# A change to a kernel

A Trainium2 kernel in raw Bass. Each change is traced through the code before it is run; then its result is given, and at the end why.

## The inputs

The reference program's inputs, by name, type and shape:

~~~text
L0_attn_feat_patch: float32 [2, 2048, 256]
L0_attn_ln_w: float32 [256]
L0_attn_ln_b: float32 [256]
L0_attn_in_proj_W: float32 [96, 256]
L0_attn_conv_w: float32 [96, 1, 3]
L0_attn_conv_b: float32 [96]
L0_attn_x_proj_W: float32 [38, 96]
L0_attn_dt_proj_W: float32 [96, 6]
L0_attn_dt_proj_b: float32 [96]
L0_attn_A_log: float32 [96, 16]
L0_attn_D_param: float32 [96]
L0_attn_out_proj_W: float32 [256, 96]
L0_ffn_router_w: float32 [8, 256]
L0_ffn_gate_up_proj: float32 [8, 256, 1024]
L0_ffn_down_proj: float32 [8, 512, 256]
L0_ffn_shared_gate_w: float32 [256, 512]
L0_ffn_shared_up_w: float32 [256, 512]
L0_ffn_shared_down_w: float32 [512, 256]
L0_c: float32 [2, 256]
L0_wmod: float32 [256, 1536]
~~~

## The kernel

This version passes the check below. Parts that the changes do not touch are left out, as marked.

~~~python
import concourse.bass as bass
from concourse import mybir
from contextlib import ExitStack
F32 = mybir.dt.float32
BF16 = mybir.dt.bfloat16
I32 = mybir.dt.int32
ALU = mybir.AluOpType
ACT = mybir.ActivationFunctionType
AX = mybir.AxisListType
P = 128
B, L, D = 2, 2048, 256
DI, NS, RK = 96, 16, 6
E, FF = 8, 512
KD, KF = D // P, FF // P
CH = 512
NC = L // CH
TPC = CH // P
U = B * TPC
# ... lines 19 to 22 left out
NTILE = NA + NB
RT = NT + E - 1
SR = 3 * B * NS
# ... lines 26 to 32 left out
CONV, SILU, SPLIT, ABS, LOG_IN, LOG, STEP, STEP_U = 0, 1, 4, 16, 17, 18, 19, 20
# ... lines 34 to 36 left out
PRO_SLOTS = STEP_U + 1
# ... lines 38 to 40 left out
SA, CA, GA, SB, CB, GB = range(6)
class Chain:
# ... lines 43 to 49 left out
    def wait(self, n=None):
        self.eng.wait_ge(self.sem, self.off + (self.n if n is None else n))
        if self.met is not None:
            self.eng.sem_inc(self.met, 1)
    def link(self, ins):
        self.inc(ins)
        self.wait()
    def loop(self, base, it, per):
        self.off, self.n = base + it * per, 0
    def end(self, base, per, times):
        assert self.n == per, ("steps of the loop", self.n, per)
        self.off, self.n = 0, base + per * times
def flat(ap):
    return ap.rearrange("p a n -> p (a n)")
def adaln_block(nc, x, lnw, lnb, inW, convw, convb, xW, dtW, dtb, alog, dpar, outW, rW, guW, dnW,
                sgW, suW, sdW, cond, wmod, consts, selc, out):
    ctx = ExitStack()
    with ctx:
# ... lines 68 to 73 left out
        R = sb("R", [P, NT, D])
# ... lines 75 to 80 left out
        MODB = sb("MODB", [P, B, 3, D])
# ... lines 82 to 90 left out
        tmp = sb("tmp", [P, 2, D])
        yb = sb("yb", [P, 2, D])
        h2s = sb("h2s", [P, 2, D])
# ... lines 94 to 118 left out
        MODA = carve(B, 3, D)
        winT = carve(3, KD, P)
        wxBT, wxCT = carve(2, SR), carve(2, SR)
        wxDT = carve(2, B * RK)
        wdtT = carve(2, P)
        woutT = carve(3, D)
        par = carve(2, 6)
        Apar = carve(NTILE)
# ... lines 127 to 135 left out
        BsCs = carve(NC * CH).bitcast(BF16).rearrange("p (m a c) -> p m a c", m=NC, a=2)
        cv = carve(2, CH)
        bc = carve(2, CH)
        vz = carve(2, CH)
        et = carve(2, CH)
        dr = carve(CH)
# ... lines 142 to 156 left out
        cB = carve(KD, B, P)
        assert at[0] <= E * EW
        HF = H[:, TPC:NT // B, :].rearrange("p t d -> p (t d)")
        inR = HF[:, 0:3 * D].rearrange("p (k d) -> p k d", k=3)
        xR = HF[:, 768:768 + 6 * P].rearrange("p (m x d) -> p m x d", m=3, x=2)
        dtR = HF[:, 1536:1536 + 2 * B * RK].rearrange("p (x r) -> p x r", x=2)
        outR = HF[:, 1600:1600 + 3 * KD * P].rearrange("p (k m d) -> p k m d", k=KD, m=3)
# ... lines 164 to 170 stand in the diff
                 "rv3 sq3 nm3 n3 h2 h3 ht htv gu sgs a atp atv y3 r3 lgc "
                 "oh rk pos s1 xr scd xt0 xt1 ht5 htv5 gu5 sg5 a5 at5 atv5 y5 yb5 ysd0 ysd1 fin od").split() + [f"gt{i}" for i in range(GS)] + "pi pv mx gg atl htl atl5 htl5 st00 st01 st10 st11 st20 st21 wh wlg wld wsh wsl spl rld".split()
        S = {n: sem("s_" + n) for n in names}
        WM = H[:, NT - KD * 3 * 2:NT, :].rearrange("p (k t) d -> p k (t d)", k=KD)
        SELF = WR[:, base_dyn:base_dyn + NTILE * P]
        block = ctx.enter_context(nc.Block())
        def tok(c, u):
            if u < 0:
                c, u = c - 1, u + U
            return (u // TPC) * (NT // B) + c * TPC + u % TPC
        def batch(u):
            return u % U // TPC
        def Rt(c, u):
            return flat(R[:, bass.ds(tok(c, u), 1), :])
        def Ht(c, u):
            return flat(H[:, bass.ds(tok(c, u), 1), :])
        def uu(c, X):
            return XIN[:, X, bass.ds(c * CH, CH)]
        def dl(c, X):
            return flat(H[:, bass.ds(c * TPC + X * TPC // 2, TPC // 2), :])
        def ww(c, X):
            return flat(H[:, bass.ds(NT // B + c * TPC + X * TPC // 2, TPC // 2), :])
        SLOT = [R[:, b * NT // B:b * NT // B + 2 * TPC, :].rearrange("p t d -> p (t d)") for b in range(B)]
        spill = [nc.dram_tensor(f"spill{b}", [P, 2 * TPC * D], F32, kind="Internal").ap() for b in range(B)]
# ... lines 195 to 202 left out
        def landed(e, part):
            return S[f"st{STAGE[e]}{part}"], 16 * STAGE[:e + 1].count(STAGE[e])
        def wgu(W, k, half):
            return W[:, k * 2 * FF + half * FF:k * 2 * FF + (half + 1) * FF]
        def wdn(W, k):
            return W[:, KD * 2 * FF + k * D:KD * 2 * FF + (k + 1) * D]
        SMALL = [0]
# ... lines 210 to 218 stand in the diff
                return None
            return u
        def reused(c, i):
            return not isinstance(c, int) or c >= 1 or i >= 2
        def scanned(c):
            return not isinstance(c, int) or c < NC
        def expert_at(c, j):
            e, r = divmod(j - EXPERTS_FROM, EXPERTS_EVERY)
            return e if isinstance(c, int) and c == NC and r == 0 and 0 <= e < E else None
# ... lines 228 to 233 left out
        def there(f, u):
            return not isinstance(f, int) or 0 <= f * U + u < NT
        @block.sync
        def _(sp):
            def small(dst, src):
                sp.dma_start(dst, src).then_inc(S["sm"], 16)
# ... lines 240 to 243 left out
            sp.dma_start(CST[:, :], consts).then_inc(S["cst"], 16)
            sp.dma_start(SELF[0:SR, :], selc).then_inc(S["cst"], 16)
            sp.dma_start(WM, wmod.rearrange("(k p) n -> p k n", p=P)).then_inc(S["wm"], 16)
            for k in range(KD):
                for b in range(B):
                    sp.dma_start(cT[:, k, b:b + 1], cond[b, k * P:(k + 1) * P].rearrange("(p a) -> p a", a=1)) \
                        .then_inc(S["wm"], 16)
            sp.wait_ge(S["z0"], 1)
# ... lines 252 to 255 left out
            for m in range(2):
                r0 = RK + m * NS
                for rep in range(3):
                    q = rep * B * NS
                    small(xR[q:q + NS, m, 0, 0:DI], xW[r0:r0 + NS, :])
                    small(xR[q + NS:q + 2 * NS, m, 0, DI:P], xW[r0:r0 + NS, 0:D1A])
                    small(xR[q + NS:q + 2 * NS, m, 1, 0:D1B], xW[r0:r0 + NS, D1A:DI])
            small(xR[0:RK, 2, 0, 0:DI], xW[0:RK, :])
            small(xR[RK:2 * RK, 2, 0, DI:P], xW[0:RK, 0:D1A])
            small(xR[RK:2 * RK, 2, 1, 0:D1B], xW[0:RK, D1A:DI])
            small(dtR[0:DI, 0, 0:RK], dtW)
            small(dtR[DI:P, 0, RK:2 * RK], dtW[0:D1A, :])
            small(dtR[0:D1B, 1, RK:2 * RK], dtW[D1A:DI, :])
            small(dtR[D1B:P, 1, RK:2 * RK], dtW[D1A:DI, :])
# ... lines 270 to 289 left out
            small(Apar[0:DI, 0:NA], alog)
            small(Apar[DI:P, 0:NA], alog[0:D1A, :])
            small(Apar[0:D1B, NA:NTILE], alog[D1A:DI, 0:NB])
            small(Apar[D1B:P, NA:NTILE], alog[D1A:DI, NB:NS])
            for t in range(RT):
                sp.dma_start(xs[t * P:(t + 1) * P, :], zero[:, :]).then_inc(S["xsz"], 16)
            sp.wait_ge(S["xev"], 2 * NC)
            for k in range(KD):
                sp.dma_start(wgu(STG, k, 0), sgW[k * P:(k + 1) * P, :]).then_inc(S["ws"], 16)
                sp.dma_start(wgu(STG, k, 1), suW[k * P:(k + 1) * P, :]).then_inc(S["ws"], 16)
            sp.dma_start(STG[:, KD * 2 * FF:EW].rearrange("p (k n) -> p k n", k=KF),
                         sdW.rearrange("(k p) n -> p k n", p=P)).then_inc(S["ws"], 16)
# ... lines 302 to 306 left out
            sp.wait_ge(S["st"], NC * NTILE)
# ... lines 308 to 322 left out
            def load(t, slot):
                sp.dma_start(tmp[:, slot, :], xs[bass.ds(t * P, P), :]).then_inc(S[f"xt{slot}"], 16)
            def store(t, slot):
                sp.wait_ge(S["yb5"], t + 1)
                sp.dma_start(ys[bass.ds(t * P, P), :], yb[:, slot, :]).then_inc(S[f"ysd{slot}"], 16)
# ... lines 328 to 331 left out
            with sp.Fori(0, (RT - 5) // 2) as k:
                for s in range(2):
                    sp.wait_ge(S["ht5"], k * 2 + (4 + s))
                    load(k * 2 + (5 + s), (5 + s) % 2)
                    store(k * 2 + s, s)
            for t in range(RT - 5, RT):
                store(t, t % 2)
        @block.gpsimd
        def _(gp):
            ch = Chain(gp, S["pch"])
# ... lines 342 to 348 stand in the diff
                    gp.sem_inc(S["holdp"], 1)
# ... lines 350 to 356 stand in the diff
                if a not in (0, 1):
                    return
                q, T_ = B * NS, nc.gpsimd
                if k >= 5 and c is not None:
                    gp.wait_ge(S["st"], c * NTILE + j + 1)
                    gp.sem_inc(S["holdp"], 1)
                src, dst = bc[0:SR, a, :], flat(BsCs[0:SR, bass.ds(n, 1), a, :])
                if k == 0:
                    gp.wait_ge(S["pv"], n * ITEMS + 1 + a)
                    gp.sem_inc(S["holdp"], 1)
                    ch.link(T_.tensor_copy(mid[0:SR, :], src))
                elif k == 1:
                    ch.link(T_.tensor_copy(dst, mid[0:SR, :]))
                elif k == 2:
                    ch.link(T_.tensor_tensor(spl[0:SR, 0, :], src, mid[0:SR, :], ALU.subtract))
                elif k == 3:
                    ch.link(T_.tensor_copy(mid[0:SR, :], spl[0:SR, 0, :]))
                elif k == 4:
                    ch.link(T_.tensor_tensor(spl[0:SR, 1, :], spl[0:SR, 0, :], mid[0:SR, :], ALU.subtract))
                elif k == 5:
                    ch.link(T_.tensor_copy(flat(BsCs[q:2 * q, bass.ds(n, 1), a, :]), mid[q:2 * q, :]))
                else:
                    T_.tensor_copy(flat(BsCs[2 * q:3 * q, bass.ds(n, 1), a, :]), spl[2 * q:3 * q, 1, :]) \
                        .then_inc(S["bs"], 1)
                    gp.wait_ge(S["bs"], n * 2 + a + 1)
                    gp.sem_inc(S["holdp"], 1)
            def scan_tile(c, i):
                gp.wait_ge(S["sc"], c * NTILE + i + 1)
                gp.wait_ge(S["cs"], c * NTILE + i + 1)
                if reused(c, i):
                    gp.wait_ge(S["y"], c * NTILE + i - 1)
                nc.gpsimd.tensor_tensor(g[:, i % 2, :], hs[:, i % 2, :], cs[:, i % 2, :], ALU.mult) \
                    .then_inc(S["g"], 1)
                nc.gpsimd.tensor_copy(state[:, i:i + 1], hs[:, i % 2, CH - 1:CH]).then_inc(S["st"], 1)
            def ffn_input(f, u):
                q = f * U
                gp.wait_ge(S["n3"], q + u + 1)
                gp.sem_inc(S["holdp"], 1)
                ch.link(nc.gpsimd.tensor_tensor(Ht(f, u), Ht(f, u), MODB[:, batch(u), CB - 3, :], ALU.mult))
                if there(f, u - 2):
                    gp.wait_ge(S["ht"], q + u - 1)
                    gp.sem_inc(S["holdp"], 1)
                nc.gpsimd.tensor_tensor(h2s[:, u % 2, :], Ht(f, u), MODB[:, batch(u), SB - 3, :], ALU.add) \
                    .then_inc(S["h2"], 1)
                gp.wait_ge(S["h2"], q + u + 1)
                gp.sem_inc(S["holdp"], 1)
                nc.gpsimd.tensor_tensor(Ht(f, u), Ht(f, u), MODB[:, batch(u), SB - 3, :], ALU.add) \
                    .then_inc(S["h3"], 1)
            def slot(c, n, j):
                if scanned(c):
                    scan_tile(c, j)
                if n is not None:
                    pro_slot(c, n, j)
                if (u := tile_at(c - 1, j, IN_T - 2)) is not None:
                    ffn_input(c - 1, u)
                if (e := expert_at(c, j)) is not None:
                    gp.wait_ge(S["wh"], 2 * e + 1)
                    if e >= E - 2:
                        gp.wait_ge(S["wld"], E - 2)
# ... lines 416 to 422 stand in the diff
            with gp.Fori(2, NC - 1) as c:
                ch.loop(b0, c - 2, per)
                walk(slot, c, c + 1)
            ch.end(b0, per, NC - 3)
            walk(slot, NC - 1, None)
            walk(slot, NC, None, LAST_SLOTS)
            gp.wait_ge(S["pos"], 1)
            gp.wait_ge(S["xsz"], 16 * RT)
            for t in range(NT):
                gp.wait_ge(S["xr"], t + 1)
                gp.indirect_dma_start(out=xs[:, :], out_offset=bass.IndirectOffsetOnAxis(ap=posi[:, t:t + 1], axis=0),
                                      in_=H[:, t, :], in_offset=None).then_inc(S["scd"], 16)
            gp.wait_ge(S["ysd0"], 16 * ((RT + 1) // 2))
            gp.wait_ge(S["ysd1"], 16 * (RT // 2))
            for t in range(NT):
                if t >= GS:
                    gp.wait_ge(S[f"gt{t % GS}"], 16 * (t // GS))
                gp.indirect_dma_start(out=H[:, t, :], out_offset=None, in_=ys[:, :],
# ... lines 441 to 443 left out
        def _(act):
            act.wait_ge(S["wm"], 16 * 5)
            nc.scalar.activation(scT[:, :, :], cT[:, :, :], ACT.Silu).then_inc(S["a0"], 1)
# ... lines 447 to 449 left out
            def normed(c, nms):
                act.wait_ge(S[nms], c + 1)
                act.sem_inc(S["holda"], 1)
            def normalise_x(c):
                act.wait_ge(S["nm1"], c * 2 + 2)
                act.sem_inc(S["holda"], 1)
                for u in range(U):
                    nc.scalar.activation(Ht(c, u), Rt(c, u), ACT.Identity, bias=nm[:, 0, u:u + 1],
                                         scale=rs[:, 0, u:u + 1]).then_inc(S["n1"], 1)
            def normalise_h(c):
                root(c, 1, "rv2", "sq2")
                normed(c, "nm2")
                for u in range(U):
                    nc.scalar.activation(z[:, u, :], Ht(c, u), ACT.Identity, bias=nm[:, 1, u:u + 1],
                                         scale=rs[:, 1, u:u + 1]).then_inc(S["z1"], 1)
            def front(c):
                normalise_h(c)
                for b in range(B):
                    act.wait_ge(S["zt"], c * U + (b + 1) * TPC)
                    nc.scalar.activation(flat(zT[:, b, :, :]), flat(PS[:, KD * b:KD * b + KD, :]), ACT.Copy) \
                        .then_inc(S["zev"], 1)
                if not isinstance(c, int) or c + 2 < NC:
                    normalise_x(c + 2)
                act.wait_ge(S["xin"], c + 1)
                act.sem_inc(S["holda"], 1)
                for X in range(2):
                    nc.scalar.activation(XIN[:, X, bass.ds(c * CH + 1, CH)], PS[:, 4 + X, :], ACT.Identity,
                                         bias=bia[:, X:X + 1]).then_inc(S["xev"], 1)
            act.wait_ge(S["rv1"], 1)
            nc.scalar.activation(rsx[:, :], rsx[:, :], ACT.Sqrt).then_inc(S["sq1"], 1)
            normalise_x(0)
            act.wait_ge(S["sm"], SMALL[0])
            nc.scalar.activation(Apar[:, :], Apar[:, :], ACT.Exp).then_inc(S["a0"], 1)
            act.wait_ge(S["m0"], 1)
            act.wait_ge(S["t0"], 1)
            normalise_x(1)
            act.wait_ge(S["m1"], 1)
# ... lines 487 to 493 stand in the diff
                        act.wait_ge(S["cv"], n * 2 + X + 1)
                        act.sem_inc(S["holda"], 1)
                        nc.scalar.activation(uu(n, X), cv[:, X, :], ACT.Silu, bias=par[:, X, 3:4]).then_inc(S["u"], 1)
# ... lines 497 to 507 stand in the diff
                    for X in range(2):
                        nc.scalar.activation(et[:, X, :], vz[:, X, :], ACT.Abs).then_inc(S["ab"], 1)
                    for X in range(2):
                        act.wait_ge(S["ab"], n * 2 + X + 1)
                        nc.scalar.activation(et[:, X, :], et[:, X, :], ACT.Exp, scale=-1.0).then_inc(S["ex"], 1)
                if j == LOG:
                    for X in range(2):
                        act.wait_ge(S["wl"], n * 2 + X + 1)
                        nc.scalar.activation(cv[:, X, :], cv[:, X, :], ACT.Ln).then_inc(S["sp"], 1)
            def scan_tile(c, i):
# ... lines 518 to 522 left out
                act.sem_inc(S["holda"], 1)
                nc.scalar.activation(dA[:, i % 2, :], dl(c, X), ACT.Exp, scale=Apar[:, i:i + 1]) \
# ... lines 525 to 528 left out
                nc.scalar.activation(cs[:, i % 2, :], PS[:, 2, :], ACT.Copy).then_inc(S["cs"], 1)
            def rows_in(f, u):
                nc.scalar.activation(Ht(f, u), Rt(f, u), ACT.Identity, bias=nm[:, 0, u % U:u % U + 1],
                                     scale=rs[:, 0, u % U:u % U + 1]).then_inc(S["n3"], 1)
            def ffn_slot(f, j):
                q = f * U
                if (u := tile_at(f, j, HID_HI)) is not None:
                    act.wait_ge(S["atp"], q + u + 1)
                    nc.scalar.activation(flat(aT[:, u % 2, 0, :, :]), PS[:, 6, :], ACT.Copy).then_inc(S["atv"], 1)
                if (u := tile_at(f, j, IN_HI)) is not None:
                    act.wait_ge(S["ht"], q + u + 1)
                    nc.scalar.activation(flat(hT[:, u % 2, 0, :, :]), PS[:, 6, 0:D], ACT.Copy).then_inc(S["htv"], 1)
                if (u := tile_at(f, j, TANH)) is not None:
# ... lines 542 to 549 left out
                if (u := tile_at(f, j, IN_T - 4)) is not None and not 0 <= u < 2:
                    rows_in(f, u)
            def high_parts(hi, src, n, half):
                nc.scalar.activation(hi, src, ACT.Copy, scale=0.5 if half else 1.0).then_inc(S[n], 1)
# ... lines 554 to 557 left out
                for m, (lo, n) in enumerate(((0, KD * 2 * FF), (KD * 2 * FF, KF * D))):
                    act.wait_ge(*landed(e, m))
                    high_parts(WRh[:, e * EW + lo:e * EW + lo + n], raw(e)[m][:, 0:n], "wh", m == 1)
            def slot(c, n, j):
                if scanned(c):
                    scan_tile(c, j)
                if n is not None:
                    pro_slot(c, n, j)
# ... lines 566 to 575 stand in the diff
            with act.Fori(2, NC - 1) as c:
                walk(slot, c, c + 1)
            walk(slot, NC - 1, None)
            walk(slot, NC, None, LAST_SLOTS)
            act.wait_ge(S["s1"], 1)
            nc.scalar.activation(S1[:, :], S1[:, :], ACT.Sigmoid).then_inc(S["a0"], 1)
            act.wait_ge(S["a0"], 3)
            act.wait_ge(S["h3"], NT)
            for t in range(NT):
                nc.scalar.activation(H[:, t, :], H[:, t, :], ACT.Copy, scale=S1[:, t:t + 1]).then_inc(S["xr"], 1)
            def step5(s, par_):
                if not isinstance(s, int) or s < RT:
                    act.wait_ge(S["ht5"], s + 1)
                    nc.scalar.activation(flat(hT[:, par_, 0, :, :]), PS[:, 2, 0:D], ACT.Copy).then_inc(S["htv5"], 1)
                if not isinstance(s, int) or 1 <= s <= RT:
# ... lines 591 to 593 left out
                if not isinstance(s, int) or 2 <= s <= RT + 1:
                    act.wait_ge(S["at5"], s - 1)
                    nc.scalar.activation(flat(aT[:, par_, 0, :, :]), PS[:, 6, :], ACT.Copy).then_inc(S["atv5"], 1)
            for s in range(3):
                step5(s, s % 2)
            with act.Fori(0, (RT - 3) // 2) as k:
# ... lines 600 to 609 left out
        def _(v):
# ... lines 611 to 616 left out
            ch.link(V.memset(par[:, :, :], 0.0))
            V.memset(zero[:, :], 0.0).then_inc(S["z0"], 1)
# ... lines 619 to 622 left out
            v.wait_ge(S["a0"], 1)
            V.tensor_copy(cB[:, :, :, :], scT[:, :, :].unsqueeze(3).to_broadcast([P, KD, B, P])).then_inc(S["b0"], 1)
# ... lines 625 to 630 left out
            v.wait_ge(S["cst"], 32)
# ... lines 632 to 651 left out
            def modulate(c):
# ... lines 653 to 656 left out
                for u in range(U):
                    ch.wait(n0 + u + 1)
                    V.tensor_tensor(Ht(c, u), Ht(c, u), MODA[:, u // TPC, SA, :], ALU.add).then_inc(S["h1"], 1)
            def stats_h(c):
                if not isinstance(c, int) or c >= 1:
                    v.wait_ge(S["z1"], c * U)
                v.wait_ge(S["h1"], c * U + U)
                if ch.met is not None:
                    v.sem_inc(S["holdv"], 1)
                stats(Ht, 1, c, "rv2")
            def front(c):
                mean_term(1, c, "sq2", "nm2")
                if not isinstance(c, int) or c + 1 < NC:
                    modulate(c + 1)
                if not isinstance(c, int) or c + 2 < NC:
                    norm_in(c + 2)
                if not isinstance(c, int) or c + 1 < NC:
                    stats_h(c + 1)
            norm_in(0)
            v.wait_ge(S["m0"], 1)
            for b in range(B):
                for j in range(3):
                    for hf in range(2):
                        m = 2 * j + hf
                        dst = (MODA if m < 3 else MODB)[:, b, m % 3, :]
                        src = PS[:, 3 * b + j, hf * D:(hf + 1) * D]
                        if m in (CA, CB):
                            ch.inc(V.tensor_scalar(dst, src, 1.0, None, ALU.add))
# ... lines 685 to 687 left out
            v.sem_inc(S["mev"], 1)
# ... lines 689 to 694 left out
            for m, dst, n in ((0, wxBT, SR), (1, wxCT, SR), (2, wxDT, B * RK)):
                for X in range(2):
                    ch.inc(V.tensor_copy(dst[:, X, :], PS[:, 2 + (2 * m + X) // 4, ((2 * m + X) % 4) * P:((2 * m + X) % 4) * P + n]))
            for X in range(2):
                ch.inc(V.tensor_copy(wdtT[0:B * RK, X, :], PS[0:B * RK, 3, (2 + X) * P:(3 + X) * P]))
# ... lines 700 to 705 left out
            ch.link(V.tensor_copy(wrp[:, 0, :, :], wrT[:, :, :]))
            ch.link(V.tensor_tensor(wrp[:, 1, :, :], wrT[:, :, :], wrp[:, 0, :, :], ALU.subtract))
            v.sem_inc(S["e0"], 1)
            v.wait_ge(S["w0"], 1)
            ch.inc(V.tensor_copy(bia[:, :], PS[:, 7, 0:2]))
            for m in range(3):
                for k in range(KD):
# ... lines 713 to 720 stand in the diff
                ch.link(V.tensor_scalar(mag, gate, -1.0, None, ALU.mult))
                ch.inc(V.tensor_scalar(sgn, sgn, 2.0, -1.0, ALU.mult, ALU.add))
# ... lines 723 to 731 stand in the diff
                ch.loop(b0, c, per)
                front(c)
# ... lines 734 to 742 stand in the diff
                    ch.link(V.tensor_scalar(cv[:, X, :], XIN[:, X, bass.ds(n * CH, CH)], par[:, X, 0:1], None, ALU.mult))
                    ch.link(V.scalar_tensor_tensor(cv[:, X, :], XIN[:, X, bass.ds(n * CH + 1, CH)], par[:, X, 1:2],
                                                   cv[:, X, :], ALU.mult, ALU.add))
                    V.scalar_tensor_tensor(cv[:, X, :], XIN[:, X, bass.ds(n * CH + 2, CH)], par[:, X, 2:3],
                                           cv[:, X, :], ALU.mult, ALU.add).then_inc(S["cv"], 1)
                if j == ABS:
                    v.wait_ge(S["pv"], n * ITEMS + ITEMS)
                    for X in range(2):
                        V.tensor_scalar(dl(n, X), vz[:, X, :], 0.0, None, ALU.max).then_inc(S["mx"], 1)
                if j == LOG_IN:
                    for X in range(2):
                        v.wait_ge(S["ex"], n * 2 + X + 1)
                        ch.link(V.tensor_scalar(cv[:, X, :], et[:, X, :], 1.0, None, ALU.add))
                        V.scalar_tensor_tensor(et[:, X, :], cv[:, X, :], -1.0, et[:, X, :], ALU.add, ALU.subtract) \
                            .then_inc(S["wl"], 1)
                if j == STEP:
                    for X in range(2):
                        v.wait_ge(S["mx"], n * 2 + X + 1)
                        v.wait_ge(S["sp"], n * 2 + X + 1)
                        ch.link(V.tensor_tensor(dl(n, X), dl(n, X), cv[:, X, :], ALU.add))
                        V.tensor_tensor(dl(n, X), dl(n, X), et[:, X, :], ALU.subtract).then_inc(S["dlt"], 1)
                if j == STEP_U:
                    for X in range(2):
                        v.wait_ge(S["dlt"], n * 2 + X + 1)
                        v.wait_ge(S["u"], n * 2 + X + 1)
                        ch.inc(V.scalar_tensor_tensor(ww(n, X), dl(n, X), 0.001, uu(n, X), ALU.mult, ALU.mult))
                    ch.wait()
            def y_out(c, X):
                v.wait_ge(S["y"], c * NTILE + (NA if X == 0 else NTILE))
                V.scalar_tensor_tensor(ysb[:, X, :], uu(c, X), par[:, X, 5:6], PS[:, 3, :],
                                       ALU.mult, ALU.add).then_inc(S["ye"], 1)
            def scan_tile(c, i):
                X = int(i >= NA)
                v.wait_ge(S["bb"], c * NTILE + i + 1)
                ch.link(V.tensor_tensor(PS[:, i % 2, :], ww(c, X), PS[:, i % 2, :], ALU.mult))
# ... lines 778 to 781 left out
                V.tensor_tensor_scan(hs[:, i % 2, :], dA[:, i % 2, :], PS[:, i % 2, :], state[:, i:i + 1],
                                     ALU.mult, ALU.add).then_inc(S["sc"], 1)
                if i == NA:
                    y_out(c, 0)
            def proj_slot(c, f, j):
                if j == 0:
                    y_out(f, 1)
                if (k := proj_in(c, j)) is not None:
                    bank = proj_bank(c, k)
                    v.wait_ge(S["o"], f * U + 2 * k + 2)
                    for u in (2 * k, 2 * k + 1):
                        ch.link(V.tensor_tensor(yb[:, u % 2, :], PS[:, bank, (u % 2) * D:(u % 2 + 1) * D],
                                                MODA[:, u // TPC, GA, :], ALU.mult))
                        V.tensor_tensor(Rt(f, u), Rt(f, u), yb[:, u % 2, :], ALU.add).then_inc(S["x1"], 1)
                if j == STATS:
# ... lines 797 to 799 left out
                    ch.met = S["holdv"]
                    v.sem_inc(S["holdv"], 1)
                    stats(Rt, 0, f, "rv3")
# ... lines 803 to 805 left out
            def ffn_slot(f, j):
                q = f * U
                if (u := tile_at(f, j, HID_HI)) is not None:
# ... lines 809 to 811 left out
                if (u := tile_at(f, j, IN_HI)) is not None:
# ... lines 813 to 815 left out
                if (u := tile_at(f, j, HID)) is not None:
                    v.wait_ge(S["rt"], q + u + 1)
# ... lines 818 to 821 left out
                    ch.link(V.scalar_tensor_tensor(av[:, p, :], sg[:, p, :], 1.0, PS[:, 5, :], ALU.add, ALU.mult))
                    V.tensor_tensor(av[:, p, :], av[:, p, :], PS[:, 4, :], ALU.mult).then_inc(S["a"], 1)
                if (u := tile_at(f, j, RES)) is not None:
                    v.wait_ge(S["y3"], q + u + 1)
                    ch.link(V.tensor_tensor(tmp[:, u % 2, :], PS[:, 7, D:2 * D], MODB[:, batch(u), GB - 3, :], ALU.mult))
                    V.tensor_tensor(Rt(f, u), Rt(f, u), tmp[:, u % 2, :], ALU.add).then_inc(S["r3"], 1)
            def low_parts(lo, hi, src, n, half):
                V.scalar_tensor_tensor(lo, src, 0.5 if half else 1.0, hi, ALU.mult, ALU.subtract).then_inc(S[n], 1)
            def split_expert(e):
                v.wait_ge(S["wh"], 2 * e + 2)
                if e >= E - 2:
                    v.wait_ge(S["wlg"], E - 2)
                lo, hi = e * EW + KD * 2 * FF, (e + 1) * EW
                low_parts(WRl[:, lo:hi], WRh[:, lo:hi], raw(e)[1][:, 0:KF * D], "wld", True)
            def slot(c, n, j):
                if scanned(c):
# ... lines 838 to 852 stand in the diff
            b0 = ch.n
            per = (4 + 2 + 2 + 2) + NTILE + U + (2 * U + 1) + 2 * U
            with v.Fori(2, NC - 1) as c:
                ch.loop(b0, c - 2, per)
                walk(slot, c, c + 1)
            ch.end(b0, per, NC - 3)
            walk(slot, NC - 1, None)
            walk(slot, NC, None, LAST_SLOTS)
# ... lines 861 to 867 left out
            scr = h2s[:, :, :].rearrange("p a d -> p (a d)")
            seen = tmp[:, 0, 0:NT]
            nots = tmp[:, 1, 0:NT]
            ch.link(V.tensor_reduce(S1[:, :], LG[:, :, :], axis=AX.X, op=ALU.max))
            v.sem_inc(S["s1"], 1)
            mx = yb[:, 0, 0:NT]
# ... lines 874 to 876 left out
            for e in range(E):
                ch.link(V.tensor_scalar(nots, seen, -1.0, 1.0, ALU.mult, ALU.add))
                ch.inc(V.tensor_tensor(oh[:, :, e], eq[:, :, e], nots, ALU.mult))
# ... lines 880 to 887 left out
            for e in range(E):
                ch.inc(V.tensor_tensor_scan(inc_[:, e, :], ones_row, cum[:, e, :], 0.0, ALU.mult, ALU.add))
            ch.wait()
            cmp_ = scr[:, NT * E:2 * NT * E].rearrange("p (e t) -> p e t", e=E)
            nti = yb[:, 0, 64:64 + E]
            ends = yb[:, 0, 80:80 + E]
            offs = yb[:, 0, 96:96 + E]
            ch.link(V.tensor_tensor(cmp_, inc_[:, :, NT - 1:NT].to_broadcast([P, E, NT]), jrow, ALU.is_gt))
            ch.link(V.tensor_reduce(nti, cmp_, axis=AX.X, op=ALU.add))
            ch.link(V.tensor_tensor_scan(ends, one[:, 0:E], nti, 0.0, ALU.mult, ALU.add))
            ch.link(V.tensor_tensor(offs, ends, nti, ALU.subtract))
            ch.link(V.tensor_scalar(offs, offs, float(P), None, ALU.mult))
            ch.link(V.tensor_tensor(inc_, inc_, cum, ALU.subtract))
            ch.link(V.tensor_tensor(inc_, inc_, offs.unsqueeze(2).to_broadcast([P, E, NT]), ALU.add))
            ch.link(V.tensor_tensor(rk, rk, inc_.rearrange("p e t -> p t e"), ALU.add))
            ch.link(V.tensor_tensor(rk, rk, oh, ALU.mult))
            ch.link(V.tensor_reduce(mx, rk, axis=AX.X, op=ALU.add))
# ... lines 905 to 913 left out
            def step5(s, par_):
# ... lines 915 to 918 left out
                if not isinstance(s, int) or 1 <= s <= RT:
# ... lines 920 to 922 left out
                    V.tensor_tensor(av[:, p, :], av[:, p, :], PS[:, 4 * p, :], ALU.mult).then_inc(S["a5"], 1)
# ... lines 924 to 927 left out
                if not isinstance(s, int) or s >= 3:
                    q = 1 - par_
                    v.wait_ge(S["y5"], s - 2)
                    if not isinstance(s, int) or s >= 5:
                        v.wait_ge(S[f"ysd{q}"], (s - 3) // 2 * 16 if isinstance(s, int) else ysw[0])
                    V.tensor_copy(yb[:, q, :], PS[:, 3, 0:D]).then_inc(S["yb5"], 1)
# ... lines 934 to 936 left out
            b0 = ch.n
            with v.Fori(0, (RT - 5) // 2) as k:
                ch.loop(b0, k, 2)
# ... lines 940 to 942 left out
            ch.end(b0, 2, (RT - 5) // 2)
# ... lines 944 to 946 left out
            b0 = ch.n
            for t in range(NT):
                v.wait_ge(S[f"gt{t % GS}"], 16 * (t // GS + 1))
                ch.link(V.tensor_tensor(H[:, t, :], H[:, t, :], MODB[:, t // (NT // B), GB - 3, :], ALU.mult))
                V.tensor_tensor(R[:, t, :], R[:, t, :], H[:, t, :], ALU.add).then_inc(S["fin"], 1)
        @block.tensor
        def _(pe):
            T = nc.tensor
            pe.wait_ge(S["cst"], 32)
            pe.wait_ge(S["b0"], 1)
            for b in range(B):
                for j in range(3):
                    for k in range(KD):
                        last = T.matmul(PS[:, 3 * b + j, :], cB[:, k, b, :], WM[:, k, j * CH:(j + 1) * CH],
                                        start=(k == 0), stop=(k == KD - 1))
            last.then_inc(S["m0"], 1)
            pe.wait_ge(S["mev"], 1)
            pe.wait_ge(S["sm"], SMALL[0])
            pe.wait_ge(S["z0"], 1)
            for m in range(3):
                for k in range(KD):
                    T.transpose(PS[:, m // 2, ((m % 2) * KD + k) * P:((m % 2) * KD + k + 1) * P],
                                inR[:, m, k * P:(k + 1) * P], ident)
            for m, n in ((0, SR), (1, SR), (2, B * RK)):
                for X in range(2):
                    j = 2 * m + X
                    T.transpose(PS[:, 2 + j // 4, (j % 4) * P:(j % 4) * P + n], xR[0:n, m, X, :], ident[0:n, 0:n])
            for X in range(2):
                T.transpose(PS[0:B * RK, 3, (2 + X) * P:(3 + X) * P], dtR[:, X, :], ident)
            for m in range(3):
                for k in range(KD):
                    T.transpose(PS[:, 4 + m // 2, ((m % 2) * KD + k) * P:((m % 2) * KD + k + 1) * P],
                                outR[:, k, m, :], ident)
            for k in range(KD):
                last = T.transpose(PS[:, 5, (2 + k) * P:(2 + k) * P + E], rR[0:E, k * P:(k + 1) * P], ident[0:E, 0:E])
            last.then_inc(S["t0"], 1)
            pe.wait_ge(S["e0"], 1)
            for X, ms in ((0, (0, 1)), (1, (2,))):
                j, n = 0, len(ms) * KD
                for m in ms:
                    for k in range(KD):
                        last = T.matmul(PS[:, 7, X:X + 1], winT[:, m, k, :], lnbc[:, k:k + 1],
                                        start=(j == 0), stop=(j == n - 1))
# ... lines 990 to 996 stand in the diff
                    for k in range(KD):
                        last = T.transpose(PS[:, KD * b + k, i * P:(i + 1) * P], z[:, u, k * P:(k + 1) * P], ident)
                    last.then_inc(S["zt"], 1)
                pe.wait_ge(S["zev"], c * B + B)
                for X, ops in ((0, ((0, 0), (1, 1))), (1, ((2, 1),))):
                    j, n = 0, len(ops) * KD
                    for m, b in ops:
                        for k in range(KD):
                            last = T.matmul(PS[:, 4 + X, :], winT[:, m, k, :], zT[:, b, k, :],
# ... lines 1006 to 1011 stand in the diff
                if not isinstance(n, int) or n * ITEMS + k >= 1:
                    pe.wait_ge(S["pv"], n * ITEMS + k)
                if c is not None:
                    if (u := tile_at(c - 1, j - 1, HID)) is not None:
                        pe.wait_ge(S["a"], (c - 1) * U + u + 1)
                    if there(c - 1, 0) and j - 1 in PROJ:
                        pe.wait_ge(S["x1"], (c - 1) * U + 2 * PROJ[j - 1] + 2)
                if k < 3:
                    w, r = ((wxBT, SR), (wxCT, SR), (wxDT, B * RK))[k]
# ... lines 1021 to 1029 stand in the diff
                    pe.wait_ge(S["sc"], c * NTILE + i - 1)
                T.matmul(PS[:, i % 2, :], sel[0:SR, i, :], flat(BsCs[0:SR, bass.ds(c, 1), 0, :]), start=True, stop=True) \
                    .then_inc(S["bb"], 1)
            def bcast_C(c, i):
                if not isinstance(c, int) or c + i >= 1:
                    pe.wait_ge(S["cs"], c * NTILE + i)
                T.matmul(PS[:, 2, :], sel[0:SR, i, :], flat(BsCs[0:SR, bass.ds(c, 1), 1, :]), start=True, stop=True) \
                    .then_inc(S["cb"], 1)
            def sum_states(c, i):
# ... lines 1039 to 1043 left out
                T.matmul(PS[:, 3, :], ident, g[:, i % 2, :],
                         start=(i in (0, NA)), stop=(i in (NA - 1, NTILE - 1))).then_inc(S["y"], 1)
            def scan_tile(c, n, i):
                if n is not None and i == NTILE - 2:
# ... lines 1048 to 1050 left out
                elif n is not None:
# ... lines 1052 to 1054 left out
                elif n is not None:
# ... lines 1056 to 1058 left out
            def proj_pair(c, f, k):
# ... lines 1060 to 1062 left out
                for u in (2 * k, 2 * k + 1):
                    b, i = u // TPC, u % TPC
                    o = PS[:, bank, (u % 2) * D:(u % 2 + 1) * D]
                    if b == 0:
                        last = T.matmul(o, ysb[:, 0, i * P:(i + 1) * P], woutT[:, 0, :], start=True, stop=True)
                    else:
                        T.matmul(o, ysb[:, 0, i * P:(i + 1) * P], woutT[:, 1, :], start=True, stop=False)
                        last = T.matmul(o, ysb[:, 1, i * P:(i + 1) * P], woutT[:, 2, :], start=False, stop=True)
                    last.then_inc(S["o"], 1)
            def proj_slot(c, f, n, j):
                if (k := PROJ.get(j)) is not None:
                    if k == 0:
                        if n is not None:
                            pe.wait_ge(S["pv"], n * ITEMS)
                    elif n is not None:
                        pe.wait_ge(S["pv"], n * ITEMS + k)
# ... lines 1079 to 1083 left out
            def transposes(bank, src, sname):
                for k in range(KD):
                    last = T.transpose(PS[:, bank, k * P:(k + 1) * P], src[:, k * P:(k + 1) * P], ident)
                last.then_inc(S[sname], 1)
            def product(o, n, lhs, wh, wl):
                for k in range(n):
                    T.matmul(o, lhs[:, 0, k, :], wh(k), start=(k == 0), stop=False)
                    T.matmul(o, lhs[:, 0, k, :], wl(k), start=False, stop=False)
                    last = T.matmul(o, lhs[:, 1, k, :], wh(k), start=False, stop=(k == n - 1))
                return last
            def a_transposes(p, sname):
                for k in range(KF):
                    last = T.transpose(PS[:, 6, k * P:(k + 1) * P], av[:, p, k * P:(k + 1) * P], ident)
                last.then_inc(S[sname], 1)
            def router(p):
                for m in range(KD * 4):
                    last = T.matmul(PS[:, 7, 0:E], hT[:, p, m // 2 % 2, m // 4, :], wrp[:, m % 2, m // 4, :],
                                    start=(m == 0), stop=(m == KD * 4 - 1))
                last.then_inc(S["rt"], 1)
            def ffn_slot(c, f, n, j):
                q = f * U
                if (u := tile_at(f, j, IN_T)) is not None:
# ... lines 1106 to 1110 left out
                    transposes(6, h2s[:, u % 2, :], "ht")
                if (u := tile_at(f, j, UP)) is not None:
                    if n is not None and j - 1 in ITEM:
                        pe.wait_ge(S["pv"], n * ITEMS + ITEM[j - 1] + 1)
# ... lines 1115 to 1123 left out
                if (u := tile_at(f, j, GATE)) is not None:
# ... lines 1125 to 1129 left out
                if (u := tile_at(f, j, HID_T)) is not None:
# ... lines 1131 to 1136 left out
                if (u := tile_at(f, j, DOWN)) is not None:
# ... lines 1138 to 1144 left out
            def slot(c, n, j):
                if scanned(c):
                    scan_tile(c, n, j)
                if j == 0 and there(c - 1, 0):
                    sum_states(c - 1, NTILE - 1)
                if not scanned(c) and j < U // 2:
                    proj_pair(c, c - 1, j)
                ffn_slot(c, c - 1, n, j)
                if scanned(c) and there(c - 1, 0):
# ... lines 1154 to 1160 stand in the diff
            bcast_C(0, 0)
            walk(slot, 0, 1)
            pe.wait_ge(S["wsl"], 2)
            walk(slot, 1, 2)
            with pe.Fori(2, NC - 1) as c:
                walk(slot, c, c + 1)
            walk(slot, NC - 1, None)
            walk(slot, NC, None, LAST_SLOTS)
            pe.wait_ge(S["oh"], 1)
            oh = flat(sg[:, :, :])[:, 0:NT * E]
            T.matmul(PS[:, 0, 0:NT * E], ltri, oh, start=True, stop=True)
            T.matmul(PS[:, 1, 0:NT * E], one[:, :], oh, start=True, stop=True).then_inc(S["rk"], 1)
# ... lines 1173 to 1175 left out
            def part(W, e, lo, n):
                return W[:, bass.ds(e * EW + lo, n)]
            def step5(s, par_, k2):
                if not isinstance(s, int) or s < RT:
                    pe.wait_ge(S[f"xt{par_}"], k2 * 16 + 16)
                    if not isinstance(s, int) or s >= 1:
                        pe.wait_ge(S["htl5"], s)
                    transposes(2, tmp[:, par_, :], "ht5")
                if not isinstance(s, int) or 1 <= s <= RT:
# ... lines 1185 to 1187 left out
                    if not isinstance(s, int) or s >= 3:
                        pe.wait_ge(S["a5"], s - 2)
                    for half in range(2):
                        last = product(PS[:, 4 * p + half, :], KD, hT[:, p],
                                       lambda k: part(WRh, e, k * 2 * FF + half * FF, FF),
                                       lambda k: part(WRl, e, k * 2 * FF + half * FF, FF))
                    last.then_inc(S["gu5"], 1)
                if not isinstance(s, int) or 2 <= s <= RT + 1:
                    pe.wait_ge(S["a5"], s - 1)
                    if not isinstance(s, int) or s >= 3:
                        pe.wait_ge(S["atl5"], s - 2)
                    a_transposes(par_, "at5")
                if not isinstance(s, int) or s >= 3:
                    e = pe.value_load(eidi[0:1, bass.ds(s - 3, 1)], min_val=0, max_val=E - 1)
                    pe.wait_ge(S["atl5"], s - 2)
                    if not isinstance(s, int) or s >= 4:
                        pe.wait_ge(S["yb5"], s - 3)
                    product(PS[:, 3, 0:D], KF, aT[:, 1 - par_], lambda k: part(WRh, e, KD * 2 * FF + k * D, D),
                            lambda k: part(WRl, e, KD * 2 * FF + k * D, D)).then_inc(S["y5"], 1)
            for s in range(4):
                step5(s, s % 2, s // 2)
            with pe.Fori(0, (RT - 5) // 2) as k:
# ... lines 1210 to 1217 left out
def _consts():
# ... lines 1219 to 1223 left out
    cst = np.concatenate([ident, ltri, jrow, jtile], 1)
# ... lines 1225 to 1244 left out
~~~

## The check

Each version is built for the chip and then run in the instruction-level simulator with its race detector on. The run must end, and the outputs must be finite and agree with the reference within bounds. A version can fail by a data race, a semaphore race, a deadlock, NaN or inf, wrong values, a read of memory that it has not written, or a refusal by the build. The simulator fills memory that was never written with NaN and refuses most reads of bytes that still belong to an earlier tile. The race detector takes semaphore waits and drains, with what follows from them, as order. Queue order serves between TensorE's matmuls and transposes, except in the row-tile case below; on another engine it does not order a compute instruction's write after an earlier compute instruction's read, whatever the distance. It also counts as data races, when nothing orders them, two engines on one PSUM bank and 32-partition quadrant, reads included; two matmuls from different row tiles of one tiling mode into one bank and quadrant; and two Pool instructions in which different Q7 cores both read or both write the same 16 partitions, the cores being counted from each operand's start partition. A wait on an engine's compute instruction covers its earlier compute instructions. Most reads of SBUF or PSUM bytes last written under another tensor's name are refused, padding included.

## Change 1, to the kernel above

~~~diff
--- before.py
+++ after.py
@@ -164,7 +164,7 @@
         rR = HF[:, 2368:2368 + D]
         ROWS_END = 2368 + D
         PS = ctx.enter_context(nc.psum_tensor("PS", [P, 8, CH], F32))
-        names = ("z0 mev gates ex wl ab rt holda holdv holdp x sm wt wm cst ws wr xsz "
+        names = ("z0 r0l mev gates ex wl ab rt holda holdv holdp x sm wt wm cst ws wr xsz "
                  "d0 dch ach pch a0 t0 e0 w0 b0 m0 m1 "
                  "rv1 sq1 nm1 n1 h1 rv2 sq2 nm2 z1 zt zev xin xev "
                  "cv u dbc drr zz sp r1 dlt bs bb cb da cs sc g st y ye o x1 r0 "
@@ -210,9 +210,11 @@
         def walk(slot, c, n, slots=NTILE):
             for j in range(slots):
                 slot(c, n, j)
-        def lead(pro_slot):
-            for j in range(PRO_SLOTS):
+        def lead(pro_slot, part):
+            for j in range(*((0, 8), (8, 14), (14, PRO_SLOTS))[part]):
                 pro_slot(None, 0, j)
+        def item_bank(c):
+            return 5 if c is not None else 6
         def tile_at(f, j, after):
             u, r = divmod(j - FIRST - after, 3)
             if r != 0 or u >= U or not there(f, u):
@@ -342,7 +344,7 @@
             gp.wait_ge(S["gates"], 1)
             ch.met = S["holdp"]
             b0 = ch.n
-            with gp.Fori(0, NC) as c:
+            with gp.Fori(0, NC // 2) as c:
                 ch.loop(b0, c, 2 * U)
                 for u in range(U):
                     gp.wait_ge(S["h1"], c * U + u + 1)
@@ -350,7 +352,7 @@
                     ch.link(nc.gpsimd.tensor_tensor(tmp[:, u % 2, :], Ht(c, u),
                                                     MODA[:, u // TPC, GA, :], ALU.mult))
                     ch.link(nc.gpsimd.tensor_tensor(Rt(c, u), Rt(c, u), tmp[:, u % 2, :], ALU.add))
-            ch.end(b0, 2 * U, NC)
+            ch.end(b0, 2 * U, NC // 2)
             gp.sem_inc(S["r0"], 1)
             def pro_slot(c, n, j):
                 a, k = divmod(j - SPLIT, SPLIT_OPS)
@@ -416,7 +418,8 @@
                     lo, hi = e * EW, e * EW + KD * 2 * FF
                     nc.gpsimd.tensor_tensor(WRl[:, lo:hi], raw(e)[0][:, 0:KD * 2 * FF], WRh[:, lo:hi], ALU.subtract) \
                         .then_inc(S["wlg"], 1)
-            lead(pro_slot)
+            for part in range(3):
+                lead(pro_slot, part)
             walk(slot, 0, 1)
             walk(slot, 1, 2)
             b0, per = ch.n, U + 2 * (SPLIT_OPS - 1)
@@ -487,7 +490,6 @@
             with act.Fori(0, NC - 2) as c:
                 front(c)
             front(NC - 2)
-            front(NC - 1)
             def pro_slot(c, n, j):
                 if j == SILU:
                     for X in range(2):
@@ -497,11 +499,11 @@
                 if (k := ITEM.get(j - 1)) is not None:
                     act.wait_ge(S["pi"], n * ITEMS + k + 1)
                     if k < 2:
-                        nc.scalar.activation(bc[0:SR, k, :], PS[0:SR, 5, :], ACT.Copy).then_inc(S["pv"], 1)
+                        nc.scalar.activation(bc[0:SR, k, :], PS[0:SR, item_bank(c), :], ACT.Copy).then_inc(S["pv"], 1)
                     elif k == 2:
-                        nc.scalar.activation(dr[0:B * RK, :], PS[0:B * RK, 5, :], ACT.Copy).then_inc(S["pv"], 1)
+                        nc.scalar.activation(dr[0:B * RK, :], PS[0:B * RK, item_bank(c), :], ACT.Copy).then_inc(S["pv"], 1)
                     else:
-                        nc.scalar.activation(vz[:, k - 3, :], PS[:, 5, :], ACT.Identity, bias=par[:, k - 3, 4:5]) \
+                        nc.scalar.activation(vz[:, k - 3, :], PS[:, item_bank(c), :], ACT.Identity, bias=par[:, k - 3, 4:5]) \
                             .then_inc(S["pv"], 1)
                 if j == ABS:
                     act.wait_ge(S["pv"], n * ITEMS + ITEMS)
@@ -566,10 +568,13 @@
                 ffn_slot(c - 1, j)
                 if (e := expert_at(c, j)) is not None:
                     split_expert(e)
-            lead(pro_slot)
+            lead(pro_slot, 0)
+            front(NC - 1)
+            lead(pro_slot, 1)
             act.wait_ge(S["ws"], 16 * (2 * KD + 1))
             high_parts(WSh[:, 0:KD * 2 * FF], STG[:, 0:KD * 2 * FF], "wsh", False)
             high_parts(WSh[:, KD * 2 * FF:EW], STG[:, KD * 2 * FF:EW], "wsh", True)
+            lead(pro_slot, 2)
             act.wait_ge(S["wsl"], 2)
             walk(slot, 0, 1)
             walk(slot, 1, 2)
@@ -713,8 +718,7 @@
                     ch.inc(V.tensor_scalar(winT[:, m, k, :], winT[:, m, k, :], lnwc[:, k:k + 1], None, ALU.mult))
             ch.wait()
             v.sem_inc(S["m1"], 1)
-            stats_h(0)
-            for gate in (MODA[:, :, GA, :], MODB[:, :, GB - 3, :]):
+            def bound_gate(gate):
                 sgn = tmp[:, :, :]
                 mag = yb[:, :, :]
                 ch.inc(V.tensor_scalar(sgn, gate, 0.0, None, ALU.is_ge))
@@ -723,9 +727,9 @@
                 ch.link(V.tensor_tensor(mag, mag, gate, ALU.max))
                 ch.link(V.tensor_scalar(mag, mag, 0.25, None, ALU.max))
                 ch.link(V.tensor_tensor(gate, sgn, mag, ALU.mult))
-            v.wait_ge(S["a0"], 2)
-            ch.link(V.tensor_scalar(Apar[:, :], Apar[:, :], -0.001, None, ALU.mult))
+            bound_gate(MODA[:, :, GA, :])
             v.sem_inc(S["gates"], 1)
+            stats_h(0)
             ch.met = S["holdv"]
             b0, per = ch.n, 2 * U + 1 + U
             with v.Fori(0, NC - 2) as c:
@@ -734,9 +738,7 @@
             ch.end(b0, per, NC - 2)
             ch.met = None
             front(NC - 2)
-            front(NC - 1)
-            v.wait_ge(S["xev"], 2 * NC)
-            v.wait_ge(S["r0"], 1)
+            v.wait_ge(S["xev"], 4)
             def pro_slot(c, n, j):
                 if j in (CONV, CONV + 1):
                     X = j - CONV
@@ -838,15 +840,26 @@
                     scan_tile(c, j)
                 if n is not None:
                     pro_slot(c, n, j)
+                if isinstance(c, int) and c == 0 and j < U * (NC - NC // 2):
+                    late, u = NC // 2 + j // U, j % U
+                    ch.link(V.tensor_tensor(yb[:, j % 2, :], Ht(late, u), MODA[:, u // TPC, GA, :], ALU.mult))
+                    V.tensor_tensor(Rt(late, u), Rt(late, u), yb[:, j % 2, :], ALU.add).then_inc(S["r0l"], 1)
                 if there(c - 1, 0):
                     proj_slot(c, c - 1, j)
                 ffn_slot(c - 1, j)
                 if (e := expert_at(c, j)) is not None:
                     split_expert(e)
-            lead(pro_slot)
+            lead(pro_slot, 0)
+            front(NC - 1)
+            bound_gate(MODB[:, :, GB - 3, :])
+            v.wait_ge(S["a0"], 2)
+            ch.link(V.tensor_scalar(Apar[:, :], Apar[:, :], -0.001, None, ALU.mult))
+            lead(pro_slot, 1)
             v.wait_ge(S["wsh"], 2)
             low_parts(WSl[:, 0:KD * 2 * FF], WSh[:, 0:KD * 2 * FF], STG[:, 0:KD * 2 * FF], "wsl", False)
             low_parts(WSl[:, KD * 2 * FF:EW], WSh[:, KD * 2 * FF:EW], STG[:, KD * 2 * FF:EW], "wsl", True)
+            v.wait_ge(S["r0"], 1)
+            lead(pro_slot, 2)
             v.wait_ge(S["wsl"], 2)
             walk(slot, 0, 1)
             walk(slot, 1, 2)
@@ -990,7 +1003,7 @@
                         j += 1
             last.then_inc(S["w0"], 1)
             pe.wait_ge(S["m1"], 1)
-            with pe.Fori(0, NC) as c:
+            def front(c):
                 for u in range(U):
                     b, i = u // TPC, u % TPC
                     pe.wait_ge(S["z1"], c * U + u + 1)
@@ -1006,6 +1019,8 @@
                                             start=(j == 0), stop=(j == n - 1))
                             j += 1
                 last.then_inc(S["xin"], 1)
+            with pe.Fori(0, NC - 1) as c:
+                front(c)
             def pro_slot(c, n, j):
                 if (k := ITEM.get(j)) is None:
                     return
@@ -1021,9 +1036,9 @@
                     if k == 0:
                         pe.wait_ge(S["u"], n * 2 + 2)
                     for X in range(2):
-                        last = T.matmul(PS[0:r, 5, :], w[:, X, :], uu(n, X), start=(X == 0), stop=(X == 1))
+                        last = T.matmul(PS[0:r, item_bank(c), :], w[:, X, :], uu(n, X), start=(X == 0), stop=(X == 1))
                 else:
-                    last = T.matmul(PS[:, 5, :], wdtT[0:B * RK, k - 3, :], dr[0:B * RK, :], start=True, stop=True)
+                    last = T.matmul(PS[:, item_bank(c), :], wdtT[0:B * RK, k - 3, :], dr[0:B * RK, :], start=True, stop=True)
                 last.then_inc(S["pi"], 1)
             def bcast_B(c, i):
                 if reused(c, i):
@@ -1154,7 +1169,10 @@
                     proj_slot(c, c - 1, n, j)
                 if n is not None:
                     pro_slot(c, n, j)
-            lead(pro_slot)
+            lead(pro_slot, 0)
+            front(NC - 1)
+            lead(pro_slot, 1)
+            lead(pro_slot, 2)
             pe.wait_ge(S["bs"], 2)
             bcast_B(0, 0)
             bcast_B(0, 1)
~~~

### Trace

1. Hunks in order.
- Names: a new semaphore `r0l`.
- `lead(pro_slot, part)`: slots 0..7, 8..13 and 14..20. `item_bank(None)` is bank 6, otherwise 5.
- Pool gate loop: `Fori(0, NC // 2)`, chunks 0 and 1; touches `tmp`, R, H, MODA; `r0` follows it.
- Pool calls its three lead parts in a row.
- Scalar: `front(NC - 1)` moves between lead parts 0 and 1; items are read from bank 6 in the lead; shared weight splits fall before part 2.
- Vector: `bound_gate(gate)` over `tmp` and `yb`; the MODA call comes before `gates`, the MODB call after lead part 0 and `front(NC - 1)`; the `-0.001` scaling of Apar moves; the wait on `xev` falls from 8 to 4; the `r0` wait moves to before part 2; chunks 2 and 3 are gated in walk 0, counted on `r0l`.
- Tensor: `front(c)`, a loop of NC-1 trips, the last front after lead part 0; items go to bank 6 in the lead.

2. Numbers. TPC = 4, U = 8, NC = 4. The Pool loop makes two trips, c = 0 and 1, each with 8 tiles. On each tile it waits `h1` at `c * U + u + 1`, then links a write of `tmp[:, u % 2, :]` and an add that reads it into `Rt(c, u)`. `ch.end(b0, 2 * U, NC // 2)` counts 16 steps a trip over two trips, which agrees with the two linked steps a tile. The last tile waits `h1` >= 16.

3. The lowered `xev` wait. Conv for n = 0 reads `XIN` columns up to 513. Scalar writes chunk c at `c * CH + 1`, so columns 1..512 are chunk 0 and 513 is the first of chunk 1. Two fronts give `xev` = 4, and both chunks are in. The Silu writes of `uu(0, X)` cover columns 0..511, and the later front(3) writes from 1537, so these do not meet.

4. Could the interleaving of lead part 0 with front(3) deadlock? Vector does conv 0 and 1, then waits for `sq2` of chunk 3. Scalar does Silu after `cv`, evacuates items after `pi`, then runs `normalise_h(3)`. Its `rv2` comes from `stats_h(3)` inside Vector's front(2), already issued before the lead. Tensor does its part 0 items, fed by `u` and `pv`, then front(3), fed by `z1`. All three engines keep the same order, so no cycle appears in the printed lines.

5. Bank 6. Front uses banks 0..3 (`KD * b + k`) and 4..5 (`4 + X`). Items in the lead sit in bank 6; Tensor waits `pv` before reusing it and Scalar waits `pi` before reading. The change from bank 5 keeps the item products clear of front(3). It closes on those two waits.

6. The gate buffers. `bound_gate` has `sgn = tmp[:, :, :]` and `mag = yb[:, :, :]`, and its first instruction is `ch.inc(V.tensor_scalar(sgn, gate, 0.0, None, ALU.is_ge))`, a write of all of `tmp`. For MODA it runs before `v.sem_inc(S["gates"], 1)`, and Pool's `gp.wait_ge(S["gates"], 1)` precedes its use of `tmp`. That call is ordered. Earlier the MODB pass was also before `gates`.

7. Question: what holds the MODB call back from Pool's loop? `bound_gate(MODB[:, :, GB - 3, :])` is now after `lead(pro_slot, 0)` and `front(NC - 1)`, while `v.wait_ge(S["r0"], 1)` comes only after the shared weight splits, before `lead(pro_slot, 2)`. `gp.sem_inc(S["r0"], 1)` is the signal that the loop is over, so it cannot serve here.

8. An indirect order is looked for. Vector's printed waits between `gates` and the call are `z1`, `h1`, its own chain and `xev` >= 4; front(3) makes `mean_term(1, 3, "sq2", "nm2")` and nothing else, since `c + 1 < NC` fails. `z1`, `sq2` and `xev` come from Scalar, and `h1` from Vector itself. Scalar's visible waits on that path are `cv`, `pi`, `nm1`, `nm2`, `zt`, `xin`: Vector or Tensor. Tensor's are `z1`, `zev`, `u`, `pv`. Pool's own signals (`r0`, `bs`, `pch`) are not among them; Tensor waits `bs` only after its whole lead. The bodies of `stats`, `norm_in`, `mean_term` and part of `modulate` are left out, but no printed data use there needs Pool: chunks 0 and 1 of R are read for x statistics before their `h1`.

9. Tracing it out: Pool may still be in tile 7 of chunk 1, writing `tmp[:, 1, :]` or reading it for `Rt`, when Vector writes `sgn` over both halves. The order `h1` gives runs from Vector to Pool only; nothing runs back. Pool's linked chain orders its own work, not Vector's. The Trainium skill's architecture page states that engines run in parallel and synchronise only through semaphores, and that unsynchronised access to one memory is a hazard. So the two writes of `tmp` are unordered; if they overlapped in time, values would also be damaged, but the detector needs only the missing order.

10. Remaining places. The late gating in walk 0 runs for j < 16: chunk 2 for j 0..7, chunk 3 for 8..15. `yb[:, j % 2, :]` at slot j was last read by the add at j-2, and the link at j-1 covers that add. `dl` and `ww` of chunk 2 are first written in walk 1, on Vector, so `Ht(2, u)` is still whole. `r0` before part 2 protects `dl(0, X)` (slot 16), which overwrites chunk 0 of H that Pool reads. `SLOT` covers only chunks 0 and 1 of R; the staging waits for it are left out.

11. Weighing: the lead split, bank 6 and the late gating hold on printed lines. The MODB bound gate reuses Pool's `tmp` before `r0` is awaited, which no visible wait orders in any schedule. The forecast is a data race on `tmp` between Vector and Pool.

Verdict before the run: it fails with a data race (chance of passing: 6 in 100).

### Result

The version failed with a data race.

~~~text
RaceCondition: Single-core race (core 0)
WRITE(tmp) without proper synchronization with prior op READ(tmp) which is Pool instruction #36, but this WRITE is only synchronized with Pool instructions through #4.
Prior Instruction I-443 :  PL TensorTensor out=[dt.float32@R_set:R[Pool_tmp_444][[8192, 128], [1, 256]]] in=[dt.float32@R_set:R[Pool_tmp_444][[8192, 128], [1, 256]], dt.float32@tmp_set:[[512, 128], [1, 256]]] op=AluOpType.add  update:S[s_pch]++1
Current Instruction I-3748 : DVE TensorScalarPtr out=[dt.float32@tmp_set:[[512, 128], [1, 512]]] in=[dt.float32@MODB_set+512:[[1536, 128], [768, 2], [1, 256]], 0] op0=AluOpType.is_ge reverse0=False op1=AluOpType.bypass reverse1=False apply_transpose=False is_tensor_scalar_addr=False is_scalar_tensor_tensor=False is_tensor_tensor_scan=False negate_second_output=False  update:S[s_dch]++1
~~~

## Trying a fix

Step 7 found this. The write is Vector's `is_ge` over all 512 columns of `tmp`; its MODB offset 512 is `GB - 3`. The prior read of half 0 is Pool's `Rt` add, instruction #36, while Vector is ordered only through #4. Awaiting `r0` before that call supplies the order.

~~~diff
--- before.py
+++ after.py
@@ -852,4 +852,5 @@
             lead(pro_slot, 0)
             front(NC - 1)
+            v.wait_ge(S["r0"], 1)
             bound_gate(MODB[:, :, GB - 3, :])
             v.wait_ge(S["a0"], 2)
@@ -859,5 +860,4 @@
             low_parts(WSl[:, 0:KD * 2 * FF], WSh[:, 0:KD * 2 * FF], STG[:, 0:KD * 2 * FF], "wsl", False)
             low_parts(WSl[:, KD * 2 * FF:EW], WSh[:, KD * 2 * FF:EW], STG[:, KD * 2 * FF:EW], "wsl", True)
-            v.wait_ge(S["r0"], 1)
             lead(pro_slot, 2)
             v.wait_ge(S["wsl"], 2)
~~~

`r0` follows Pool's last linked add, so every Pool use of `tmp` then precedes the `is_ge`. Pool's loop needs `h1` only up to 16, which Vector has given before its lead, so no cycle arises. The moved wait still precedes slot 16 and its write of `dl(0, X)`, and no chain count changes. The risk left is a second fault that the first hid, chiefly where `STG` or the shared weight buffers lie, since those lines are left out. Chance of passing: 83 in 100.

The patched version passed the check.

The pass confirms that awaiting `r0` before the MODB call orders the two uses of `tmp`; the patched version was not run on a chip. The patch cures the fault. It gives up any overlap of Pool's loop with the Apar scaling, `lead(pro_slot, 1)` and the shared weight splits on Vector. Moving the MODB call down to the old `r0` wait would keep that overlap; this was not run.

## Why change 1 failed

The deciding rule is the check's: semaphore waits and drains, with what follows from them, count as order between engines. In the passing kernel both gates were bounded before `gates`, which Pool awaits before its loop, so that one signal protected `tmp`. After the change it covers the MODA call alone.

The Trainium skill calls unsynchronised access to one memory by two engines a real hazard. A late Pool on a chip would add sign values into `R` or spoil `sgn`; whether timing brings that about is not run.

The trace in hindsight. Steps 7 to 9 decided it, and they hold. The message settles step 8's doubt about the left-out bodies of `stats`, `norm_in` and `mean_term`: they bring no order that reaches the loop's last reads of `tmp`. It names the `tmp[:, 0, :]` half, where step 9 took tile 7 and `tmp[:, 1, :]` as its instance; the one write covers both halves. Recounted: 2 trips of 16 linked steps, `xev` 4 from two fronts, column 1537 for chunk 3. Step 4 leans on the unseen `ITEM` table, and step 10 leaves the staging waits open; the patched version's pass supports both in the simulator.

To carry over. When a block that uses a shared scratch buffer is moved past the semaphore that releases another engine's loop, check whether that loop uses the same scratch and, if it does, whether some wait, direct or through other engines, orders the loop's last use of it before the moved block.
